# Layer norm, local attention, then six rotary attention and feed-forward layers

A Trainium2 kernel in raw Bass, and a series of changes to it. Each change is traced through the code, then its result is given.

The kernel normalises a [2048, 128] input, runs one local attention with 16 heads of width 8, adds the normalised result back, and then runs six layers of rotary local attention and a gated feed-forward. The rows form 16 tiles of 128, and the engines work on neighbouring tiles with buffers split by the parity of the tile or of the step, such as `ts_[:, r, :]`, `tsum[:, r, :]` and the PSUM pair `PJ`. In the layers the tensor engine projects into `PJ`, the scalar engine squares it, the vector engine forms the rotary products in `rotary`, and gpsimd raises the squared norm to the power -0.5 and scales the heads into `w_nat` in `rotate`. Counting semaphores such as `pj_act`, `n2_ready`, `pj_dve`, `pool_step` and `w_ready` order these steps, each wait being computed from the tile index. Between the large phases every compute engine posts `phase` from a drain in `end(eng)`, and `begin(eng, k)` waits for `4 * k`.

## The inputs

The reference program's inputs, by name, type and shape:

~~~text
L0_attn_x: float32 [2, 1024, 128]
L0_attn_W_attn: float32 [128, 384]
L0_attn_b_attn: float32 [384]
L0_attn_W_proj: float32 [128, 128]
L0_attn_b_proj: float32 [128]
L0_ffn_Wqkv: float32 [6, 128, 3072]
L0_ffn_q_scale: float32 [6, 64]
L0_ffn_k_scale: float32 [6, 64]
L0_ffn_Wo: float32 [6, 1024, 128]
L0_ffn_ln_g: float32 [6, 128]
L0_ffn_ln_b: float32 [6, 128]
L0_ffn_W1: float32 [6, 128, 682]
L0_ffn_b1: float32 [6, 682]
L0_ffn_W2: float32 [6, 341, 128]
L0_ffn_b2: float32 [6, 128]
~~~

## The kernel

This version passes the check below. Parts that the changes do not touch are left out, as marked.

~~~python
import concourse.bass as bass
from concourse import mybir
from contextlib import ExitStack
B, N, C, P = 2, 1024, 128, 128
TILES = B * N // P
PER_SEQ = N // P
DEPTH, HEADS, WIN = 6, 16, 32
D = 64
DA = C // HEADS
INNER = HEADS * D
FF = int(C * 4 * 2 / 3)
KEYS = WIN + P
HALF = P // 2
SPAN = HALF + WIN
FF_CHUNKS = [(0, 128), (128, 128), (256, FF - 256)]
CHUNKS = HEADS // 2
ROWS = 32
PER_ROW = ROWS // DA
SUPER = 4
SUPERS = TILES // SUPER
HB = 8 * D
PAR = 9
EPS = 1e-5
QK_AT, V_AT = [0, 1, 2, 4], [3, 5]
COLUMN = [0, INNER, HB, 2 * INNER, INNER + HB, 2 * INNER + HB]
def build(nc, x, Wa, ba, Wp, bp, Wqkv, Wo, scales, W1, W2, par, rope, ident, identb, mask, select, out):
    f32, f32r, bf16 = mybir.dt.float32, mybir.dt.float32r, mybir.dt.bfloat16
    ALU, ACT, AX = mybir.AluOpType, mybir.ActivationFunctionType, mybir.AxisListType
    ctx = ExitStack()
    with ctx:
        def sb(name, shape, dt=f32):
            return ctx.enter_context(nc.sbuf_tensor(name, shape, dt))
        def sem(name):
            return ctx.enter_context(nc.semaphore(name))
        x_nat = sb("x_nat", [P, TILES, C])
        nat2 = sb("nat2", [P, 2, TILES, C])
        y_nat, ln_nat = nat2[:, 0], nat2[:, 1]
        xA = sb("xA", [C, TILES + 1, P + 1])
        xB = sb("xB", [C, TILES + 1, P + 1])
# ... lines 40 to 57 left out
        def first_only(columns):
            at[0] += columns
            return vspace[:, at[0] - columns:at[0]]
        wa = first_only(3 * C)
        bias_p = first_only(C)
# ... lines 63 to 68 left out
        wqkv = flat2[:, 0:3 * INNER]
        sq = flat2[:, 3 * INNER:3 * INNER + 2 * HB].rearrange("p (r c) -> p r c", r=2)
        shared = sb("shared", [P, 2 * HEADS * KEYS])
        wqkv0 = shared[:, 0:3 * INNER]
        kEach = shared[:, 3 * INNER:3 * INNER + 2 * PER_ROW * KEYS].rearrange("p (a h k) -> p a h k", a=2, h=PER_ROW)
        follows = sb("follows", [P, TILES])
        half_neg = sb("half_neg", [P, TILES])
        xs = sb("xs", [C, 2, P], f32r)
        xs_lo = sb("xs_lo", [C, 2, P], f32r)
        n2 = sb("n2", [P, 2, 8])
        n2c = sb("n2c", [P, 2, 8])
        rn = sb("rn", [P, 2, 8])
        tc_ = sb("tc_", [P, 2, HB])
        ts_ = sb("ts_", [P, 2, HB])
        tsum = sb("tsum", [P, 2, HB])
        w_nat = sb("w_nat", [P, 2, HB])
        qT = sb("qT", [P, 2, 8, P])
        kT = sb("kT", [P, 2, 8, KEYS])
        v_nat = sb("v_nat", [P, 2, INNER])
# ... lines 88 to 100 left out
        hid = shared[:, 0:2 * 3 * SUPER * P].rearrange("p (a i q) -> p a i q", a=2, i=3)
        stats = sb("stats", [P, TILES, 6])
        mv = sb("mv", [P, TILES, 2])
        veps = sb("veps", [P, TILES])
        rstd = sb("rstd", [P, TILES])
        bank = [ctx.enter_context(nc.psum_tensor(f"bank{i}", [P, 512], f32)) for i in range(8)]
        PJ, SB, OB, YB = bank[0:2], bank[2:4], bank[5], bank[7]
        RING = {4: bank[4], 6: bank[6]}
        S1, QKV = (bank[2:4], bank[0:2]), bank[7]
        PROB1, PT1 = (prob[:, :, :], prob1), (pT[:, :, :], pT1)
        phase = sem("phase")
        x_in = [sem(f"x_in{s}") for s in range(SUPERS)]
        c_loaded = sem("c_loaded")
        scl_loaded, qkv_loaded, wo_loaded = sem("scl_loaded"), sem("qkv_loaded"), sem("wo_loaded")
        ffn_loaded = sem("ffn_loaded")
        edge = sem("edge")
        init_done = sem("init_done")
        rope_ready = sem("rope_ready")
        w_split, w_rest = sem("w_split"), sem("w_rest")
        n_eps, n_pow, n_norm, n_step = sem("n_eps"), sem("n_pow"), sem("n_norm"), sem("n_step")
        lnT_full, lnT_free = sem("lnT_full"), sem("lnT_free")
        a_bias, a_xs, a_pj = sem("a_bias"), sem("a_xs"), sem("a_pj")
        a_q, a_k, a_v, a_prev, a_keys = sem("a_q"), sem("a_k"), sem("a_v"), sem("a_prev"), sem("a_keys")
        a_s, a_max, a_p = sem("a_s"), sem("a_max"), sem("a_p")
        a_pt_full, a_pt_evac, a_pv = sem("a_pt_full"), sem("a_pt_evac"), sem("a_pv")
        a_seen, a_before = [sem("a_seen0"), sem("a_seen1")], [sem("a_before0"), sem("a_before1")]
        a_linv, a_o, a_ot_full, a_ot_evac = sem("a_linv"), sem("a_o"), sem("a_ot_full"), sem("a_ot_evac")
        a_wo, a_y = sem("a_wo"), sem("a_y")
        xs_ready, xs_rest = sem("xs_ready"), sem("xs_rest")
        pj_ready, pj_act, pj_dve = sem("pj_ready"), sem("pj_act"), sem("pj_dve")
        n2_ready, n2c_ready = sem("n2_ready"), sem("n2c_ready")
        pool_step, w_ready = sem("pool_step"), sem("w_ready")
        tp_full, tp_free, prev_ready = sem("tp_full"), sem("tp_free"), sem("prev_ready")
        s_ready, max_ready, p_ready = sem("s_ready"), sem("max_ready"), sem("p_ready")
        pt_full, pt_evac, pv_done = sem("pt_full"), sem("pt_evac"), sem("pv_done")
        v_seen = [sem("v_seen0"), sem("v_seen1")]
        v_prev = [sem("v_prev0"), sem("v_prev1")]
        linv_ready, o_evac = sem("linv_ready"), sem("o_evac")
        ot_full, ot_evac = sem("ot_full"), sem("ot_evac")
        wo_done, y_free = sem("wo_done"), sem("y_free")
        f_x, f_t1, f_st, f_eps, f_pow, f_xn, f_t2, f_xnT = (sem(n) for n in (
# ... lines 142 to 145 left out
        CONSTS = 16 * 9
        def at_least(eng, s, value):
            if not (isinstance(value, int) and value <= 0):
                eng.wait_ge(s, value)
        def begin(eng, k):
            at_least(eng, phase, 4 * k)
        def end(eng):
            eng.drain().then_inc(phase, 1)
        T1, T2, GATE, UP, DOWN = bank[0:2], bank[6], (bank[2], bank[4]), (bank[3], bank[5]), bank[7]
        def tiles(eng, tile, close, base):
            tile(base, 0, 0, True, False)
            tile(base + 1, 1, 1, False, False)
            with eng.Fori(1, TILES // 2 - 1) as i:
                tile(base + i * 2, i * 2, 0, False, False)
                tile(base + i * 2 + 1, i * 2 + 1, 1, False, False)
            tile(base + TILES - 2, TILES - 2, 0, False, False)
            tile(base + TILES - 1, TILES - 1, 1, False, True)
            close(base + TILES - 1, TILES - 1, 1)
        def layers(eng, layer):
            layer(0, False)
            with eng.Fori(1, DEPTH - 1) as l:
                layer(l, False)
            layer(DEPTH - 1, True)
        def seen(t, p):
            return t * 16 + (32 if p == 0 else 16)
        def prev_in(t, p):
            return t * 8 + (0 if p == 0 else 8)
        block = ctx.enter_context(nc.Block())
        @block.sync
        def _(eng):
# ... lines 176 to 179 left out
            for dst, src in ((idf[:, :], ident), (idb[:, :], identb), (wa, Wa), (wp, Wp),
                             (bias_c[:, :], ba), (bias_p, bp), (msk[:, :, :], mask),
                             (rope0[:, :, :, :], rope), (sel[:, :], select)):
                eng.dma_start(dst, src).then_inc(c_loaded, 16)
            def move_first(t, p, last=False):
                eng.wait_ge(a_v, t + 1)
# ... lines 186 to 234 left out
                    eng.dma_start(vec[:, :], par[l + 1, :, :]).then_inc(ffn_loaded, 16)
            for s in range(SUPERS):
                eng.wait_ge(out_ready, s + 1)
                eng.dma_start(out[s * SUPER * P:(s + 1) * SUPER * P, :].rearrange("(t p) c -> p t c", p=P),
                              x_nat[:, s * SUPER:(s + 1) * SUPER, :]).then_inc(out_stored, 16)
            eng.wait_ge(out_stored, 16 * SUPERS)
        @block.gpsimd
        def _(eng):
            def pow_norm(k, g):
                eng.wait_ge(n_eps, k * SUPERS + g + 1)
                nc.gpsimd.tensor_tensor(rstd[:, g * SUPER:(g + 1) * SUPER], veps[:, g * SUPER:(g + 1) * SUPER],
                                        half_neg[:, 0:SUPER], ALU.pow).then_inc(n_pow, 1)
            nc.gpsimd.memset(half_neg[:, :], -0.5).then_inc(init_done, 1)
            nc.gpsimd.memset(follows[:, :], 1.0).then_inc(init_done, 1)
            nc.gpsimd.memset(vw1[0:WIN, 0, 0, :], 0.0).then_inc(init_done, 1)
            nc.gpsimd.memset(xA[:, :, :], 0.0).then_inc(init_done, 1)
            eng.wait_ge(init_done, 4)
            nc.gpsimd.memset(follows[:, 0:TILES:PER_SEQ], 0.0).then_inc(init_done, 1)
            pow_norm(0, 0)
            pow_norm(0, 1)
            nc.gpsimd.memset(kT[:, :, :, :], 0.0).then_inc(init_done, 1)
            pow_norm(0, 2)
            pow_norm(0, 3)
            nc.gpsimd.memset(xB[:, :, :], 0.0).then_inc(init_done, 1)
            nc.gpsimd.memset(w_nat[:, :, :], 0.0).then_inc(init_done, 1)
            eng.wait_ge(init_done, 8)
            def rotate(q_idx):
                for j in range(4):
                    r, Q = j % 2, q_idx + j
                    eng.wait_ge(n2c_ready, Q + 1)
                    nc.gpsimd.tensor_tensor(rn[:, r, :], n2c[:, r, :], half_neg[:, 0:8], ALU.pow).then_inc(pool_step, 1)
                    eng.wait_ge(pj_dve, Q + 1)
                    nc.gpsimd.tensor_tensor(tsum[:, r, :], tc_[:, r, :], ts_[:, r, :], ALU.add).then_inc(pool_step, 1)
                    eng.wait_ge(pool_step, Q * 2 + 2)
                    at_least(eng, tp_full, Q - 1)
                    nc.gpsimd.tensor_tensor(
                        w_nat[:, r, :].rearrange("p (h d) -> p h d", d=D), tsum[:, r, :].rearrange("p (h d) -> p h d", d=D),
                        rn[:, r, :].rearrange("p (h o) -> p h o", o=1).to_broadcast([P, 8, D]), ALU.mult).then_inc(w_ready, 1)
            end(eng)
            begin(eng, 1)
            def split_keys(t, p):
                if isinstance(t, int) and t == 0:
# ... lines 277 to 279 left out
                at_least(eng, a_s, t * 2 - 2)
                nc.gpsimd.tensor_tensor(
                    kEach[:, p, :, :], kT[:, p, 0, :].rearrange("p (o k) -> p o k", o=1).to_broadcast([P, PER_ROW, KEYS]),
                    sel[:, :].rearrange("p (h o) -> p h o", o=1).to_broadcast([P, PER_ROW, KEYS]),
                    ALU.mult).then_inc(a_keys, 1)
            def tables(l):
                for k in range(4):
                    table(l, k)
            def table(l, k):
                eng.wait_ge(scl_loaded, (l + 1) * 16)
                nc.gpsimd.tensor_tensor(
                    ropeL[:, k, :, :].rearrange("p (b t) d -> p b (t d)", b=B),
                    rope0[:, k, :, :].rearrange("p (o t) d -> p o (t d)", o=1).to_broadcast([P, B, PER_SEQ * D]),
                    scl[:, k, :].rearrange("p (o d) -> p o d", o=1).to_broadcast([P, TILES, D]),
                    ALU.mult).then_inc(rope_ready, 1)
            def rest(l, k, first=False):
                eng.wait_ge(w_split, l * 3 + k + 1)
                cols = slice(k * INNER, (k + 1) * INNER)
                nc.gpsimd.tensor_tensor(w_lo[:, cols], (wqkv0 if first else wqkv)[:, cols], w_hi[:, cols].bitcast(f32),
                                        ALU.subtract).then_inc(w_rest, 1)
            for t in range(TILES):
                split_keys(t, t % 2)
                if t in (3, 5, 7, 9):
                    table(0, (t - 3) // 2)
                if t in (11, 13):
                    rest(0, (t - 11) // 2, True)
            rest(0, 2, True)
            end(eng)
            begin(eng, 2)
            for k in (1, 2):
                for g in range(SUPERS):
                    pow_norm(k, g)
            nc.gpsimd.memset(vw[0:WIN, 0, 0, :], 0.0).then_inc(init_done, 1)
            eng.wait_ge(init_done, 9)
            end(eng)
            begin(eng, 3)
            rotate(0)
            def layer(l, last):
                with eng.Fori(1, TILES) as n:
                    rotate((n + l * TILES) * 4)
                for s in range(SUPERS):
                    F = l * SUPERS + s
                    eng.wait_ge(f_eps, F + 1)
                    nc.gpsimd.tensor_tensor(rstd[:, 0:SUPER], veps[:, 0:SUPER], half_neg[:, 0:SUPER], ALU.pow
                                            ).then_inc(f_pow, 1)
                    if not last and s in (1, 2):
# ... lines 326 to 336 left out
        def _(eng):
            def lnT(k):
                for s in range(SUPERS):
                    K = k * SUPERS + s
                    eng.wait_ge(lnT_full, K + 1)
                    src = bank[s][:, :].rearrange("p (t q) -> p t q", t=SUPER)
                    tl = slice(s * SUPER, (s + 1) * SUPER)
                    nc.scalar.activation(xA[:, tl, 1:P + 1], src, ACT.Copy)
                    for j in range(SUPER):
                        n = s * SUPER + j + 1
                        if n % PER_SEQ:
                            nc.scalar.activation(xA[:, n, 0:1], src[:, j, P - 1:P], ACT.Copy)
            def copy_first(n, p):
                at_least(eng, a_pj, n - 1)
                nc.scalar.activation(xs0[:, p, :], xA[:, n, 1:P + 1], ACT.Copy).then_inc(a_xs, 1)
            def copy_input(n, p):
                lo = C // 2
                nc.scalar.activation(xs[0:lo, p, :], xA[0:lo, n, 1:P + 1], ACT.Copy).then_inc(xs_ready, 1)
                nc.scalar.activation(xs[lo:C, p, :], xA[lo:C, n, 0:P], ACT.Copy).then_inc(xs_ready, 1)
            def split(l, k, first=False):
                eng.wait_ge(qkv_loaded, (l + 1) * 16)
                if not first:
                    eng.wait_ge(pj_ready, l * (6 * TILES))
                cols = slice(k * INNER, (k + 1) * INNER)
                nc.scalar.activation(w_hi[:, cols], (wqkv0 if first else wqkv)[:, cols], ACT.Copy).then_inc(w_split, 1)
            def shifted(l, s):
                lo, tl = C // 2, slice(s * SUPER, (s + 1) * SUPER)
                eng.wait_ge(y_free, l * TILES + (s + 1) * SUPER)
                if s >= 2:
                    eng.wait_ge(edge, l + 1)
                    eng.wait_ge(f_t1, l * SUPERS + s - 1)
                nc.scalar.activation(xf[0:lo, s % 2, :, :], xB[0:lo, tl, 1:P + 1], ACT.Copy).then_inc(f_x, 1)
                nc.scalar.activation(xf[lo:C, s % 2, :, :], xB[lo:C, tl, 0:P], ACT.Copy).then_inc(f_x, 1)
            def qkv_first(t, p):
                eng.wait_ge(a_pj, t + 1)
# ... lines 372 to 381 left out
            def exps_first(t, p, G, b):
# ... lines 383 to 389 left out
                last.then_inc(a_p, 1)
            def heads_out_first(t):
                eng.wait_ge(a_ot_full, t + 1)
                at_least(eng, a_wo, t)
                nc.scalar.activation(oT[:, 0, 0:P], RING[4][:, 0:P], ACT.Identity, bias=bias_c[:, 2:3]).then_inc(a_ot_evac, 1)
# ... lines 395 to 403 left out
            def probs_out(t, G, b, at):
                eng.wait_ge(pt_full, t * 4 + (2 * G + b + 1))
                at_least(eng, pv_done, t * 2 + G)
                nc.scalar.activation(pT[:, 4 * b:4 * b + 4, :], RING[at][0:SPAN, :].rearrange("p (h q) -> p h q", h=4),
                                     ACT.Copy).then_inc(pt_evac, 1)
            def square(t, j, fresh=False):
                eng.wait_ge(pj_ready, t * 6 + (QK_AT[j] + 1))
                if not (fresh and j < 2):
                    at_least(eng, n2_ready, t * 4 + (j - 1))
                nc.scalar.activation(sq[:, j % 2, :], PJ[QK_AT[j] % 2][:, :], ACT.Square).then_inc(pj_act, 1)
            def values(t, p, j):
                eng.wait_ge(pj_ready, t * 6 + (V_AT[j] + 1))
                at_least(eng, v_seen[p], seen(t, p) - 32)
                at_least(eng, v_prev[1 - p], t * 8 - (0 if p == 0 else 8))
                nc.scalar.activation(v_nat[:, p, j * HB:(j + 1) * HB], PJ[V_AT[j] % 2][:, :], ACT.Copy).then_inc(pj_act, 1)
            def heads_out_T(t, G, at):
                eng.wait_ge(ot_full, t * 2 + (G + 1))
                at_least(eng, wo_done, t * 2 + (G - 1))
                nc.scalar.activation(oT[:, G, :], RING[at][:, :], ACT.Copy).then_inc(ot_evac, 1)
            def heads_T(t, p, j, at):
                eng.wait_ge(tp_full, t * 4 + (j + 1))
                at_least(eng, s_ready, t * 2 - 2)
                src = RING[at][:, :].rearrange("p (g q) -> p g q", g=4)
                g0 = 4 * (j // 2)
                dst = qT[:, p, g0:g0 + 4, :] if j % 2 == 0 else kT[:, p, g0:g0 + 4, WIN:KEYS]
                nc.scalar.activation(dst, src, ACT.Copy).then_inc(tp_free, 1)
            eng.wait_ge(init_done, 8)
            lnT(0)
            end(eng)
            begin(eng, 1)
            copy_first(0, 0)
            copy_first(1, 1)
            eng.wait_ge(a_bias, 1)
            qkv_first(0, 0)
            copy_first(2, 0)
            qkv_first(1, 1)
            exps_first(0, 0, 0, 0)
            def tile_first(t, n, p, opening, closing):
                ahead = not (isinstance(n, int) and n >= TILES - 2)
                exps_first(t, p, 0, 1)
                exps_first(t, p, 1, 0)
                exps_first(t, p, 1, 1)
                if ahead:
                    qkv_first(t + 2, p)
                    copy_first(n + 3, 1 - p)
                if isinstance(n, int) and n in (0, 1, TILES - 2):
                    split(0, min(n, 2), True)
                if not opening:
                    heads_out_first(t - 1)
                if not closing:
                    exps_first(t + 1, 1 - p, 0, 0)
# ... lines 455 to 459 left out
            begin(eng, 3)
            def start(t0, part):
                if part == 0:
                    copy_input(0, 0)
                    copy_input(1, 1)
                if part == 1:
                    square(t0, 0, True)
                    square(t0, 1, True)
                if part == 2:
                    square(t0, 2, True)
                    values(t0, 0, 0)
                if part == 3:
                    heads_T(t0, 0, 0, 6)
                    heads_T(t0, 0, 1, 4)
                    square(t0, 3, True)
                    values(t0, 0, 1)
            def layer(l, last):
# ... lines 477 to 513 left out
                def normed_T(s):
                    F = l * SUPERS + s
# ... lines 516 to 522 left out
                def gate(s, i):
# ... lines 524 to 528 left out
                    nc.scalar.activation(gl[0:m, r, :], GATE[r][0:m, :], ACT.Gelu,
                                         bias=vec[0:m, 5 + i:6 + i]).then_inc(f_act, 1)
                def close(t, n, p):
                    gate(0, 0)
                    heads_out_T(t, 1, 4)
# ... lines 534 to 561 left out
            for s in range(SUPERS):
                eng.wait_ge(lnT_full, 2 * SUPERS + s + 1)
                nc.scalar.activation(y_nat[:, s * SUPER:(s + 1) * SUPER, :],
                                     bank[s][:, :].rearrange("p (t q) -> p t q", t=SUPER), ACT.Copy
                                     ).then_inc(lnT_free, 1)
        @block.vector
        def _(eng):
            def settle(last):
                last.then_inc(n_step, 1)
                steps[0] += 1
                eng.wait_ge(n_step, steps[0])
            def moments(src, g):
                for n in range(g * SUPER, (g + 1) * SUPER):
                    last = nc.vector.bn_stats(stats[:, n, :], src[:, n, :])
                settle(last)
            def deviations(g):
                for n in range(g * SUPER, (g + 1) * SUPER):
                    last = nc.vector.bn_aggr(mv[:, n, :], stats[:, n, :])
                settle(last)
                gl4 = slice(g * SUPER, (g + 1) * SUPER)
                nc.vector.tensor_scalar(veps[:, gl4], mv[:, gl4, 1], EPS, None, ALU.add).then_inc(n_eps, 1)
            def normalise(src, k, g):
                eng.wait_ge(n_pow, k * SUPERS + g + 1)
                for n in range(g * SUPER, (g + 1) * SUPER):
                    last = nc.vector.tensor_scalar(ln_nat[:, n, :], src[:, n, :], mv[:, n, 0:1], rstd[:, n:n + 1],
                                                   ALU.subtract, ALU.mult)
                return last
            steps = [0]
            def maxima_first(t, p, G):
                for b in range(2):
                    eng.wait_ge(a_s, t * 2 + (G + 1))
                    nc.vector.tensor_reduce(nmax[:, p, 8 * G + 4 * b:8 * G + 4 * b + 4],
                                            S1[G][b][:, 0:4 * SPAN].rearrange("p (h k) -> p h k", h=4),
                                            AX.X, ALU.max, negate=True).then_inc(a_max, 1)
            def probs_first(t, G, b):
                eng.wait_ge(a_pt_full, t * 4 + (2 * G + b + 1))
                at_least(eng, a_pv, t * 2 + (G - 1))
                nc.vector.tensor_copy(PT1[G][:, 4 * b:4 * b + 4, :],
                                      RING[4 + 2 * b][0:SPAN, :].rearrange("p (h q) -> p h q", h=4)).then_inc(a_pt_evac, 1)
            def heads_out_first(t, p):
                eng.wait_ge(a_pv, t * 2 + 2)
                nc.vector.reciprocal(linv[:, p, :], lsum[:, p, :]).then_inc(a_linv, 1)
                eng.wait_ge(a_linv, t + 1)
                at_least(eng, a_ot_full, t)
                nc.vector.tensor_tensor(
                    o_nat[:, 0, 0:C].rearrange("p (h d) -> p h d", d=DA), OB[:, 0:C].rearrange("p (h d) -> p h d", d=DA),
                    linv[:, p, :].rearrange("p (h o) -> p h o", o=1).to_broadcast([P, HEADS, DA]),
                    ALU.mult).then_inc(a_o, 1)
            def residual_first(t, n):
                eng.wait_ge(a_wo, t + 1)
                nc.vector.tensor_tensor(y_nat[:, n, :], RING[6][:, 0:C], bias_p, ALU.add).then_inc(a_y, 1)
            def copy_prev_first(t, n, p):
                at_least(eng, a_k, t)
                at_least(eng, a_keys, t - 1)
                nc.vector.tensor_scalar(kT[:, p, 0, 0:WIN], kT[:, 1 - p, 0, P:KEYS], follows[:, bass.ds(n, 1)], None,
                                        ALU.mult).then_inc(a_prev, 1)
            def maxima(t, p, G):
                for b in range(2):
                    eng.wait_ge(s_ready, t * 2 + (G + 1))
                    nc.vector.tensor_reduce(nmax[:, p, 8 * G + 4 * b:8 * G + 4 * b + 4],
                                            SB[b][:, 0:4 * SPAN].rearrange("p (h k) -> p h k", h=4),
                                            AX.X, ALU.max, negate=True).then_inc(max_ready, 1)
            def heads_out(t, p, G):
                eng.wait_ge(pv_done, t * 2 + (G + 1))
# ... lines 626 to 628 left out
                nc.vector.tensor_tensor(
                    o_nat[:, G, :].rearrange("p (h d) -> p h d", d=D), OB[:, :].rearrange("p (h d) -> p h d", d=D),
                    linv[:, p, hs].rearrange("p (h o) -> p h o", o=1).to_broadcast([P, 8, D]),
                    ALU.mult).then_inc(o_evac, 1)
            def residual(t, n):
                eng.wait_ge(wo_done, t * 2 + 2)
                nc.vector.tensor_tensor(xB[:, n + 1, 0:1], YB[:, P - 1:P], xA[:, n, P:P + 1], ALU.add)
                nc.vector.tensor_tensor(xB[:, n, 1:P + 1], YB[:, 0:P], xA[:, n, 1:P + 1], ALU.add
                                        ).then_inc(y_free, 1)
            def copy_prev(t, n, p):
                at_least(eng, tp_free, t * 4)
                at_least(eng, s_ready, t * 2 - 2)
                nc.vector.tensor_scalar(kT[:, p, :, 0:WIN], kT[:, 1 - p, :, P:KEYS], follows[:, bass.ds(n, 1)], None,
                                        ALU.mult).then_inc(prev_ready, 1)
            def input_rest(t, n, p):
                eng.wait_ge(xs_ready, t * 2 + 2)
                for a, rows in ((1, slice(0, C // 2)), (0, slice(C // 2, C))):
                    nc.vector.tensor_tensor(xs_lo[rows, p, :], xA[rows, n, a:P + a], xs[rows, p, :].bitcast(f32),
                                            ALU.subtract).then_inc(xs_rest, 1)
            def rotary(t, n, j, fresh=False):
                Q, r, pj = t * 4 + j, j % 2, PJ[QK_AT[j] % 2]
                eng.wait_ge(pj_act, t * 6 + (QK_AT[j] + 1))
                if not (fresh and j < 2):
                    at_least(eng, w_ready, Q - 1)
                heads3 = "p (h d) -> p h d"
                nc.vector.tensor_reduce(n2[:, r, :], sq[:, r, :].rearrange(heads3, d=D), AX.X, ALU.add
                                        ).then_inc(n2_ready, 1)
                k = 2 * (j % 2)
                nc.vector.tensor_tensor(
                    tc_[:, r, :].rearrange(heads3, d=D), pj[:, :].rearrange(heads3, d=D),
                    ropeL[:, k, n, :].rearrange("p (o d) -> p o d", o=1).to_broadcast([P, 8, D]), ALU.mult)
                eng.wait_ge(n2_ready, Q + 1)
                nc.vector.tensor_scalar(n2c[:, r, :], n2[:, r, :], 1e-24, None, ALU.max).then_inc(n2c_ready, 1)
                for a in range(2):
                    lo, hi = a * (D // 2), (1 - a) * (D // 2)
                    last = nc.vector.tensor_tensor(
                        ts_[:, r, :].rearrange(heads3, d=D)[:, :, lo:lo + D // 2],
                        pj[:, :].rearrange(heads3, d=D)[:, :, hi:hi + D // 2],
                        ropeL[:, k + 1, n, lo:lo + D // 2].rearrange("p (o d) -> p o d", o=1
                                                                     ).to_broadcast([P, 8, D // 2]), ALU.mult)
                last.then_inc(pj_dve, 1)
            for g in range(SUPERS):
                eng.wait_ge(x_in[g], 16)
                moments(x_nat, g)
                deviations(g)
                if g:
                    normalise(x_nat, 0, g - 1).then_inc(n_norm, 1)
            normalise(x_nat, 0, SUPERS - 1).then_inc(n_norm, 1)
            end(eng)
            begin(eng, 1)
            eng.wait_ge(c_loaded, CONSTS)
            nc.vector.tensor_scalar(bias_q[:, :], bias_c[:, 0:1], DA ** -0.5, None, ALU.mult).then_inc(a_bias, 1)
            copy_prev_first(0, 0, 0)
            copy_prev_first(1, 1, 1)
            maxima_first(0, 0, 0)
            maxima_first(0, 0, 1)
            def tile_first(t, n, p, opening, closing):
                ahead = not (isinstance(n, int) and n >= TILES - 2)
                probs_first(t, 0, 0)
                if not opening:
                    heads_out_first(t - 1, 1 - p)
                if ahead:
                    copy_prev_first(t + 2, n + 2, p)
                probs_first(t, 0, 1)
                if not closing:
                    maxima_first(t + 1, 1 - p, 0)
                if not opening:
                    residual_first(t - 1, n - 1)
                if not closing:
                    maxima_first(t + 1, 1 - p, 1)
                if not opening:
                    eng.wait_ge(a_y, t)
                    nc.vector.bn_stats(stats[:, n - 1, :], y_nat[:, n - 1, :])
                probs_first(t, 1, 0)
                probs_first(t, 1, 1)
            def close(t, n, p):
                heads_out_first(t, p)
                residual_first(t, n)
                eng.wait_ge(a_y, t + 1)
                settle(nc.vector.bn_stats(stats[:, n, :], y_nat[:, n, :]))
            tiles(eng, tile_first, close, 0)
            end(eng)
            def add_up(g):
                g4 = slice(g * SUPER, (g + 1) * SUPER)
                settle(normalise(y_nat, 1, g))
                settle(nc.vector.tensor_tensor(x_nat[:, g4, :], x_nat[:, g4, :], ln_nat[:, g4, :], ALU.add))
                moments(x_nat, g)
                deviations(g)
            for g in range(SUPERS):
                deviations(g)
            for g in range(SUPERS):
                add_up(g)
                if g:
                    normalise(x_nat, 2, g - 1).then_inc(n_norm, 1)
            normalise(x_nat, 2, SUPERS - 1).then_inc(n_norm, 1)
            end(eng)
            begin(eng, 3)
            def start(l, part):
                t0 = l * TILES
                if part == 0:
                    input_rest(t0, 0, 0)
                    input_rest(t0 + 1, 1, 1)
                if part == 1:
                    eng.wait_ge(rope_ready, l * 4 + 4)
                    rotary(t0, 0, 0, True)
                if part == 2:
                    rotary(t0, 0, 1, True)
                if part == 3:
                    rotary(t0, 0, 2, True)
                if part == 4:
                    copy_prev(t0, 0, 0)
                if part == 5:
                    rotary(t0, 0, 3, True)
            def final_moments(g):
                eng.wait_ge(lnT_free, g + 1)
                moments(y_nat, g)
                deviations(g)
            def layer(l, last):
                t0 = l * TILES
                def norm_stats(s):
                    F = l * SUPERS + s
# ... lines 750 to 756 left out
                    eng.wait_ge(f_st, F + 1)
                    nc.vector.tensor_scalar(veps[:, 0:SUPER], mv[:, 0:SUPER, 1], EPS, None, ALU.add).then_inc(f_eps, 1)
                def norm(s):
                    F = l * SUPERS + s
# ... lines 761 to 767 left out
                def hidden(s, i):
                    m = FF_CHUNKS[i][1]
                    k, r = (l * SUPERS + s) * 3 + i, (s * 3 + i) % 2
                    eng.wait_ge(f_act, k + 1)
                    eng.wait_ge(f_up, k + 1)
                    nc.vector.scalar_tensor_tensor(hid[0:m, s % 2, i, :], UP[r][0:m, :], vec[0:m, 2 + i:3 + i],
                                                   gl[0:m, r, :], ALU.add, ALU.mult).then_inc(f_hid, 1)
                def output(s):
                    eng.wait_ge(f_down, l * SUPERS + s + 1)
# ... lines 777 to 780 left out
                    nc.vector.scalar_tensor_tensor(xA[:, t4, 1:P + 1], y4, vec[:, 8:9], xB[:, t4, 1:P + 1],
                                                   ALU.add, ALU.add).then_inc(f_out, 1)
                def tile(t, n, p, opening, closing):
                    maxima(t, p, 0)
# ... lines 785 to 802 left out
                    if not closing:
# ... lines 804 to 806 left out
                        rotary(t + 1, n + 1, 3)
                def close(t, n, p):
                    eng.wait_ge(y_free, t0 + PER_SEQ)
                    nc.vector.memset(xB[:, PER_SEQ, 0:1], 0.0).then_inc(edge, 1)
                    residual(t - 1, n - 1)
                    heads_out(t, p, 1)
                    residual(t, n)
# ... lines 814 to 847 left out
            def final_sum(g):
                g4 = slice(g * SUPER, (g + 1) * SUPER)
                settle(normalise(y_nat, 3, g))
                nc.vector.tensor_tensor(x_nat[:, g4, :], x_nat[:, g4, :], ln_nat[:, g4, :], ALU.add).then_inc(out_ready, 1)
            final_moments(2)
            final_sum(0)
# ... lines 854 to 857 left out
        def _(eng):
            def transposes(src, g):
                for j in range(SUPER):
                    last = nc.tensor.transpose(bank[g][:, j * P:(j + 1) * P], src(g * SUPER + j), idf[:, :])
                last.then_inc(lnT_full, 1)
            def transpose_norms(k):
                for g in range(SUPERS):
                    eng.wait_ge(n_norm, k * SUPERS + g + 1)
                    transposes(lambda n: ln_nat[:, n, :], g)
            def transpose_result(g):
                eng.wait_ge(f_out, (DEPTH - 1) * SUPERS + g + 1)
                transposes(lambda n: xA[:, n, 1:P + 1], g)
# ... lines 870 to 885 left out
            def transpose_probs_first(t, G, b):
                eng.wait_ge(a_p, t * 4 + (2 * G + b + 1))
                for i in range(4):
                    last = nc.tensor.transpose(RING[4 + 2 * b][0:SPAN, i * P:(i + 1) * P], PROB1[G][:, 4 * b + i, :], idf[:, :])
                last.then_inc(a_pt_full, 1)
# ... lines 891 to 904 left out
            def project_first(t, p):
                eng.wait_ge(a_xs, t + 1)
                at_least(eng, a_v, t)
                for k in range(2):
                    nc.tensor.matmul(QKV[:, k * P:(k + 1) * P], wa[:, k * C:(k + 1) * C], xs0[:, p, :], start=True, stop=True)
                nc.tensor.matmul(QKV[:, 2 * P:3 * P], xs0[:, p, :], wa[:, 2 * C:3 * C], start=True, stop=True
                                 ).then_inc(a_pj, 1)
            def transpose_out_first(t):
                eng.wait_ge(a_o, t + 1)
                nc.tensor.transpose(RING[4][:, 0:P], o_nat[:, 0, 0:C], idf[:, :]).then_inc(a_ot_full, 1)
            def project_out_first(t):
                eng.wait_ge(a_ot_evac, t + 1)
                nc.tensor.matmul(RING[6][:, 0:C], oT[:, 0, 0:P], wp, start=True, stop=True).then_inc(a_wo, 1)
            def tile_first(t, n, p, opening, closing):
                if not (isinstance(n, int) and n >= TILES - 2):
                    project_first(t + 2, p)
                at_least(eng, a_pt_evac, t * 4 - 1)
                transpose_probs_first(t, 0, 0)
                at_least(eng, a_pt_evac, t * 4)
                transpose_probs_first(t, 0, 1)
                if not opening:
                    weigh_first(t - 1, 1 - p, 1)
                if not closing:
                    scores_first(t + 1, n + 1, 1 - p, 0)
                if not opening:
                    eng.wait_ge(a_pt_evac, t * 4 + 1)
                    transpose_out_first(t - 1)
                if not closing:
                    scores_first(t + 1, n + 1, 1 - p, 1)
                if not opening:
                    eng.wait_ge(a_pt_evac, t * 4 + 2)
                    project_out_first(t - 1)
                weigh_first(t, p, 0)
                if opening:
                    eng.wait_ge(a_pt_evac, t * 4 + 1)
                else:
                    eng.wait_ge(a_ot_evac, t)
                transpose_probs_first(t, 1, 0)
                if opening:
                    eng.wait_ge(a_pt_evac, t * 4 + 2)
                else:
                    eng.wait_ge(a_y, t)
                transpose_probs_first(t, 1, 1)
            def close_first(t, n, p):
                weigh_first(t, p, 1)
                eng.wait_ge(a_pt_evac, t * 4 + 3)
                transpose_out_first(t)
                eng.wait_ge(a_pt_evac, t * 4 + 4)
                project_out_first(t)
# ... lines 954 to 970 left out
            def transpose_probs(t, G, b, at):
                eng.wait_ge(p_ready, t * 4 + (2 * G + b + 1))
                for i in range(4):
                    last = nc.tensor.transpose(RING[at][0:SPAN, i * P:(i + 1) * P], prob[:, 4 * b + i, :], idf[:, :])
                last.then_inc(pt_full, 1)
# ... lines 976 to 989 left out
            def project(t, p, x, fresh=False):
# ... lines 991 to 998 left out
                nc.tensor.matmul(PJ[x % 2][:, :], xs[:, p, :], rest, start=False, stop=False)
                nc.tensor.matmul(PJ[x % 2][:, :], xs_lo[:, p, :], hi, start=False, stop=True).then_inc(pj_ready, 1)
            def transpose_heads(t, j, at):
                eng.wait_ge(w_ready, t * 4 + (j + 1))
                for i in range(4):
                    last = nc.tensor.transpose(RING[at][:, i * P:(i + 1) * P], w_nat[:, j % 2, i * P:(i + 1) * P], idf[:, :])
                last.then_inc(tp_full, 1)
            def transpose_out(t, G, at):
                eng.wait_ge(o_evac, t * 2 + (G + 1))
                for i in range(4):
                    last = nc.tensor.transpose(RING[at][:, i * P:(i + 1) * P], o_nat[:, G, i * P:(i + 1) * P], idf[:, :])
                last.then_inc(ot_full, 1)
# ... lines 1011 to 1031 left out
            begin(eng, 3)
            def start(l, part):
                t0 = l * TILES
                if part == 0:
                    eng.wait_ge(w_rest, l * 3 + 3)
                    project(t0, 0, 0, True)
                    project(t0, 0, 1, True)
                if part == 1:
                    project(t0, 0, 2, True)
                    project(t0, 0, 3, True)
                if part == 2:
                    transpose_heads(t0, 0, 6)
                if part == 3:
                    transpose_heads(t0, 1, 4)
                    project(t0, 0, 4, True)
                    project(t0, 0, 5, True)
            def layer(l, last):
                t0 = l * TILES
                def transpose_in(s):
                    F = l * SUPERS + s
                    eng.wait_ge(f_x, F * 2 + 2)
                    for j in range(SUPER):
                        last = nc.tensor.transpose(T1[s % 2][:, j * C:(j + 1) * C], xf[:, s % 2, j, :], idf[:, :])
                    last.then_inc(f_t1, 1)
                def transpose_normed(s):
                    eng.wait_ge(f_xn, l * SUPERS + s + 1)
                    for j in range(SUPER):
                        last = nc.tensor.transpose(T2[:, j * P:(j + 1) * P], xn[:, j, :], idf[:, :])
                    last.then_inc(f_t2, 1)
# ... lines 1061 to 1073 left out
                def down(s):
                    F = l * SUPERS + s
# ... lines 1076 to 1083 left out
                def tile(t, n, p, opening, closing):
# ... lines 1085 to 1087 left out
                    if closing:
                        eng.wait_ge(pj_act, t * 6 + 6)
                        eng.wait_ge(pj_dve, t * 4 + 4)
                        transpose_in(0)
                    else:
# ... lines 1093 to 1104 left out
                    else:
                        project(t + 1, 1 - p, 1)
                    eng.wait_ge(tp_free, t * 4 + (2 if opening else 3))
                    transpose_heads(t, 3, 4)
                    if opening:
# ... lines 1110 to 1202 left out
    def bf16_bits(a):
        return (np.ascontiguousarray(a).view(np.uint32) >> 16).astype(np.uint16)
    return np.ascontiguousarray(rope), eye, bf16_bits(eye), bf16_bits(mask)
def kernel(L0_attn_x, L0_attn_W_attn, L0_attn_b_attn, L0_attn_W_proj, L0_attn_b_proj, L0_ffn_Wqkv, L0_ffn_q_scale,
# ... lines 1207 to 1210 left out
    A = np.ascontiguousarray
    rope, eye, eyeb, mask = _constants()
    def swap(s):
        return np.concatenate([s[:, D // 2:], s[:, :D // 2]], -1)
# ... lines 1215 to 1225 left out
    ins = {
# ... lines 1227 to 1230 left out
        "identity": eye, "identity_bf16": eyeb, "mask": mask, "select": np.tile(np.repeat(np.eye(PER_ROW, dtype=np.float32), DA, 0), (P // ROWS, 1)),
    }
    nc = bacc.Bacc("TRN2", target_bir_lowering=False, num_devices=1)
    aps = [nc.dram_tensor(k, a.shape, mybir.dt.from_np(a.dtype), kind="ExternalInput").ap() for k, a in ins.items()]
    out = nc.dram_tensor("out", (B * N, C), mybir.dt.float32, kind="ExternalOutput").ap()
# ... lines 1236 to 1239 left out
~~~

## The check

Each version is built for the chip and then run in the instruction-level simulator with its race detector on. The run must end, and the outputs must be finite and agree with the reference within bounds. A version can fail by a data race (a PSUM bank conflict among them), a semaphore race, a deadlock, NaN or inf, wrong values, a read of memory that it has not written, or a refusal by the build. The simulator fills memory that was never written with NaN and refuses most reads of bytes that still belong to an earlier tile.

## Change 1, to the kernel above

~~~diff
--- before.py
+++ after.py
@@ -21,6 +21,7 @@
 HB = 8 * D
 PAR = 9
 EPS = 1e-5
+SUMS = (1, 3)
 QK_AT, V_AT = [0, 1, 2, 4], [3, 5]
 COLUMN = [0, INNER, HB, 2 * INNER, INNER + HB, 2 * INNER + HB]
 def build(nc, x, Wa, ba, Wp, bp, Wqkv, Wo, scales, W1, W2, par, rope, ident, identb, mask, select, out):
@@ -75,7 +76,7 @@
         half_neg = sb("half_neg", [P, TILES])
         xs = sb("xs", [C, 2, P], f32r)
         xs_lo = sb("xs_lo", [C, 2, P], f32r)
-        n2 = sb("n2", [P, 2, 8])
+        n2 = sb("n2", [P, 2, 8, 2])
         n2c = sb("n2c", [P, 2, 8])
         rn = sb("rn", [P, 2, 8])
         tc_ = sb("tc_", [P, 2, HB])
@@ -129,6 +130,7 @@
         xs_ready, xs_rest = sem("xs_ready"), sem("xs_rest")
         pj_ready, pj_act, pj_dve = sem("pj_ready"), sem("pj_act"), sem("pj_dve")
         n2_ready, n2c_ready = sem("n2_ready"), sem("n2c_ready")
+        tc_done = sem("tc_done")
         pool_step, w_ready = sem("pool_step"), sem("w_ready")
         tp_full, tp_free, prev_ready = sem("tp_full"), sem("tp_free"), sem("prev_ready")
         s_ready, max_ready, p_ready = sem("s_ready"), sem("max_ready"), sem("p_ready")
@@ -257,14 +259,17 @@
             pow_norm(0, 3)
             nc.gpsimd.memset(xB[:, :, :], 0.0).then_inc(init_done, 1)
             nc.gpsimd.memset(w_nat[:, :, :], 0.0).then_inc(init_done, 1)
-            eng.wait_ge(init_done, 8)
+            nc.gpsimd.memset(n2[:, :, :, :], 1e-24).then_inc(init_done, 1)
+            eng.wait_ge(init_done, 9)
             def rotate(q_idx):
                 for j in range(4):
                     r, Q = j % 2, q_idx + j
                     eng.wait_ge(n2c_ready, Q + 1)
-                    nc.gpsimd.tensor_tensor(rn[:, r, :], n2c[:, r, :], half_neg[:, 0:8], ALU.pow).then_inc(pool_step, 1)
+                    nc.gpsimd.tensor_tensor(rn[:, r, :], n2c[:, r, :], half_neg[:, 0:8], ALU.pow
+                                            ).then_inc(pool_step, 2 if j in SUMS else 1)
                     eng.wait_ge(pj_dve, Q + 1)
-                    nc.gpsimd.tensor_tensor(tsum[:, r, :], tc_[:, r, :], ts_[:, r, :], ALU.add).then_inc(pool_step, 1)
+                    if j not in SUMS:
+                        nc.gpsimd.tensor_tensor(tsum[:, r, :], tc_[:, r, :], ts_[:, r, :], ALU.add).then_inc(pool_step, 1)
                     eng.wait_ge(pool_step, Q * 2 + 2)
                     at_least(eng, tp_full, Q - 1)
                     nc.gpsimd.tensor_tensor(
@@ -310,7 +315,7 @@
                 for g in range(SUPERS):
                     pow_norm(k, g)
             nc.gpsimd.memset(vw[0:WIN, 0, 0, :], 0.0).then_inc(init_done, 1)
-            eng.wait_ge(init_done, 9)
+            eng.wait_ge(init_done, 10)
             end(eng)
             begin(eng, 3)
             rotate(0)
@@ -427,7 +432,7 @@
                 g0 = 4 * (j // 2)
                 dst = qT[:, p, g0:g0 + 4, :] if j % 2 == 0 else kT[:, p, g0:g0 + 4, WIN:KEYS]
                 nc.scalar.activation(dst, src, ACT.Copy).then_inc(tp_free, 1)
-            eng.wait_ge(init_done, 8)
+            eng.wait_ge(init_done, 9)
             lnT(0)
             end(eng)
             begin(eng, 1)
@@ -651,22 +656,35 @@
                 if not (fresh and j < 2):
                     at_least(eng, w_ready, Q - 1)
                 heads3 = "p (h d) -> p h d"
-                nc.vector.tensor_reduce(n2[:, r, :], sq[:, r, :].rearrange(heads3, d=D), AX.X, ALU.add
+                nc.vector.tensor_reduce(n2[:, r, :, 0], sq[:, r, :].rearrange(heads3, d=D), AX.X, ALU.add
                                         ).then_inc(n2_ready, 1)
                 k = 2 * (j % 2)
-                nc.vector.tensor_tensor(
-                    tc_[:, r, :].rearrange(heads3, d=D), pj[:, :].rearrange(heads3, d=D),
-                    ropeL[:, k, n, :].rearrange("p (o d) -> p o d", o=1).to_broadcast([P, 8, D]), ALU.mult)
-                eng.wait_ge(n2_ready, Q + 1)
-                nc.vector.tensor_scalar(n2c[:, r, :], n2[:, r, :], 1e-24, None, ALU.max).then_inc(n2c_ready, 1)
-                for a in range(2):
-                    lo, hi = a * (D // 2), (1 - a) * (D // 2)
-                    last = nc.vector.tensor_tensor(
-                        ts_[:, r, :].rearrange(heads3, d=D)[:, :, lo:lo + D // 2],
-                        pj[:, :].rearrange(heads3, d=D)[:, :, hi:hi + D // 2],
-                        ropeL[:, k + 1, n, lo:lo + D // 2].rearrange("p (o d) -> p o d", o=1
-                                                                     ).to_broadcast([P, 8, D // 2]), ALU.mult)
-                last.then_inc(pj_dve, 1)
+                def by_cosine(dst):
+                    return nc.vector.tensor_tensor(
+                        dst.rearrange(heads3, d=D), pj[:, :].rearrange(heads3, d=D),
+                        ropeL[:, k, n, :].rearrange("p (o d) -> p o d", o=1).to_broadcast([P, 8, D]), ALU.mult)
+                def by_sine():
+                    for a in range(2):
+                        lo, hi = a * (D // 2), (1 - a) * (D // 2)
+                        last = nc.vector.tensor_tensor(
+                            ts_[:, r, :].rearrange(heads3, d=D)[:, :, lo:lo + D // 2],
+                            pj[:, :].rearrange(heads3, d=D)[:, :, hi:hi + D // 2],
+                            ropeL[:, k + 1, n, lo:lo + D // 2].rearrange("p (o d) -> p o d", o=1
+                                                                         ).to_broadcast([P, 8, D // 2]), ALU.mult)
+                    return last
+                def clamp():
+                    eng.wait_ge(n2_ready, Q + 1)
+                    nc.vector.tensor_reduce(n2c[:, r, :], n2[:, r, :, :], AX.X, ALU.max).then_inc(n2c_ready, 1)
+                if j in SUMS:
+                    by_sine()
+                    clamp()
+                    by_cosine(pj[:, :]).then_inc(tc_done, 1)
+                    eng.wait_ge(tc_done, t * len(SUMS) + (SUMS.index(j) + 1))
+                    nc.vector.tensor_tensor(tsum[:, r, :], pj[:, :], ts_[:, r, :], ALU.add).then_inc(pj_dve, 1)
+                else:
+                    by_cosine(tc_[:, r, :])
+                    clamp()
+                    by_sine().then_inc(pj_dve, 1)
             for g in range(SUPERS):
                 eng.wait_ge(x_in[g], 16)
                 moments(x_nat, g)
~~~

The change pads n2 with a memset 1e-24 column, clamps by a max-reduce, and for j in SUMS moves the rotary sum to the vector engine, with the cosine product written in place into pj. Two things are to be checked: whether by_sine's accesses to pj and ts_ are ordered before by_cosine and the tsum add that follow, and whether pool_step still reaches Q * 2 + 2 only after rn is written.

For j = 1 `pj` is `PJ[QK_AT[1] % 2]`, bank[1]. `by_sine()` issues two multiplies that read it and write `ts_[:, 1, :]`, and neither carries an increment. `clamp()` waits for `n2_ready` at `Q + 1`, which the reduce into `n2[:, r, :, 0]` posts, and that reduce stands before both multiplies. `by_cosine(pj[:, :])` then overwrites all 512 columns with no further wait.

So only the vector instructions up to the reduce are known to be complete, and the write to bank[1] is unordered against the sine reads of it. The Trainium skill, page "VectorE: DVE Perf Modes", says that the flush between two vector instructions is not a data-visibility fence; the harm it measures is for a read after a write, while here the detector's rule is broken. `ts_` is covered: the `tsum` add waits for `tc_done`, posted later on the same FIFO queue.

In `rotate` the pow posts 2 for j in SUMS, otherwise pow and add post 1 each. Every Q adds 2, so `Q * 2 + 2` includes the write of `rn`. The race on `pj` decides.

Verdict: it fails with a data race.

Result: the version failed with a data race.

~~~text
RaceCondition: Single-core race (core 0)
WRITE(bank1) without proper synchronization with prior op READ(bank1) which is DVE instruction #364, but this WRITE is only synchronized with DVE instructions through #363.
Prior Instruction I-4084 : DVE TensorTensor out=[dt.float32@ts__set+512:[[1024, 128], [64, 8], [1, 32]]] in=[dt.float32@bank1_set+32:[[512, 128], [64, 8], [1, 32]], dt.float32@ropeL_set+3072:[[4096, 128], [0, 8], [1, 32]]] op=AluOpType.mult 
Current Instruction I-4088 : DVE TensorTensor out=[dt.float32@bank1_set:[[512, 128], [1, 512]]] in=[dt.float32@bank1_set:[[512, 128], [1, 512]], dt.float32@ropeL_set+2048:[[4096, 128], [0, 8], [1, 64]]] op=AluOpType.mult  update:S[tc_done]++1
~~~

## Change 2, to the kernel above

~~~diff
--- before.py
+++ after.py
@@ -75,7 +75,7 @@
         half_neg = sb("half_neg", [P, TILES])
         xs = sb("xs", [C, 2, P], f32r)
         xs_lo = sb("xs_lo", [C, 2, P], f32r)
-        n2 = sb("n2", [P, 2, 8])
+        n2 = sb("n2", [P, 2, 8, 2])
         n2c = sb("n2c", [P, 2, 8])
         rn = sb("rn", [P, 2, 8])
         tc_ = sb("tc_", [P, 2, HB])
@@ -257,7 +257,8 @@
             pow_norm(0, 3)
             nc.gpsimd.memset(xB[:, :, :], 0.0).then_inc(init_done, 1)
             nc.gpsimd.memset(w_nat[:, :, :], 0.0).then_inc(init_done, 1)
-            eng.wait_ge(init_done, 8)
+            nc.gpsimd.memset(n2[:, :, :, :], 1e-24).then_inc(init_done, 1)
+            eng.wait_ge(init_done, 9)
             def rotate(q_idx):
                 for j in range(4):
                     r, Q = j % 2, q_idx + j
@@ -427,7 +428,7 @@
                 g0 = 4 * (j // 2)
                 dst = qT[:, p, g0:g0 + 4, :] if j % 2 == 0 else kT[:, p, g0:g0 + 4, WIN:KEYS]
                 nc.scalar.activation(dst, src, ACT.Copy).then_inc(tp_free, 1)
-            eng.wait_ge(init_done, 8)
+            eng.wait_ge(init_done, 9)
             lnT(0)
             end(eng)
             begin(eng, 1)
@@ -651,14 +652,14 @@
                 if not (fresh and j < 2):
                     at_least(eng, w_ready, Q - 1)
                 heads3 = "p (h d) -> p h d"
-                nc.vector.tensor_reduce(n2[:, r, :], sq[:, r, :].rearrange(heads3, d=D), AX.X, ALU.add
+                nc.vector.tensor_reduce(n2[:, r, :, 0], sq[:, r, :].rearrange(heads3, d=D), AX.X, ALU.add
                                         ).then_inc(n2_ready, 1)
                 k = 2 * (j % 2)
                 nc.vector.tensor_tensor(
                     tc_[:, r, :].rearrange(heads3, d=D), pj[:, :].rearrange(heads3, d=D),
                     ropeL[:, k, n, :].rearrange("p (o d) -> p o d", o=1).to_broadcast([P, 8, D]), ALU.mult)
                 eng.wait_ge(n2_ready, Q + 1)
-                nc.vector.tensor_scalar(n2c[:, r, :], n2[:, r, :], 1e-24, None, ALU.max).then_inc(n2c_ready, 1)
+                nc.vector.tensor_reduce(n2c[:, r, :], n2[:, r, :, :], AX.X, ALU.max).then_inc(n2c_ready, 1)
                 for a in range(2):
                     lo, hi = a * (D // 2), (1 - a) * (D // 2)
                     last = nc.vector.tensor_tensor(
~~~

The change gives n2 a second column, filled once by a gpsimd memset with 1e-24, and replaces the clamp in rotary by a max-reduce over the two columns. Two things are to be checked: whether the memset of vw is complete before its readers, with the later gpsimd wait on init_done left at 9, and whether n2[:, r, :, 1] still holds 1e-24 at every clamp.

Nine increments of `init_done` come from the memsets of `half_neg`, `follows`, `vw1`, `xA`, the strided `follows`, `kT`, `xB`, `w_nat` and `n2`; the memset of `vw` is the tenth. The later `eng.wait_ge(init_done, 9)` is therefore met without it. The next line is `end(eng)`, which posts `phase` from a drain, and the Trainium skill, page "PSUM — Partial Sum Buffer", states that a drain waits for the engine to go fully idle. `begin(eng, 3)` asks for 12, three drains from each of four engines, so the layers start with `vw` zeroed.

The memset of `n2` is covered by gpsimd's first wait at 9, which precedes its first `end(eng)`; the vector engine passes `begin(eng, 1)` only at `phase` 4. After that `rotary` writes `n2[:, r, :, 0]` alone, so column 1 keeps 1e-24. The clamp waits for `n2_ready` at `Q + 1` and takes the maximum of the pair, the value that the scalar maximum gave.

The scalar wait at 9 closes no circle: before the `n2` memset gpsimd waits for `n_eps`, posted by the vector engine after waits on `x_in`, `n_step` and `n_pow`.

Verdict: it passes the check.

Result: the version passed the check.

## Change 3, on top of change 2

~~~diff
--- before.py
+++ after.py
@@ -21,6 +21,7 @@
 HB = 8 * D
 PAR = 9
 EPS = 1e-5
+SUMS = (1, 3)
 QK_AT, V_AT = [0, 1, 2, 4], [3, 5]
 COLUMN = [0, INNER, HB, 2 * INNER, INNER + HB, 2 * INNER + HB]
 def build(nc, x, Wa, ba, Wp, bp, Wqkv, Wo, scales, W1, W2, par, rope, ident, identb, mask, select, out):
@@ -129,6 +130,7 @@
         xs_ready, xs_rest = sem("xs_ready"), sem("xs_rest")
         pj_ready, pj_act, pj_dve = sem("pj_ready"), sem("pj_act"), sem("pj_dve")
         n2_ready, n2c_ready = sem("n2_ready"), sem("n2c_ready")
+        ts_done, tc_done = sem("ts_done"), sem("tc_done")
         pool_step, w_ready = sem("pool_step"), sem("w_ready")
         tp_full, tp_free, prev_ready = sem("tp_full"), sem("tp_free"), sem("prev_ready")
         s_ready, max_ready, p_ready = sem("s_ready"), sem("max_ready"), sem("p_ready")
@@ -263,9 +265,11 @@
                 for j in range(4):
                     r, Q = j % 2, q_idx + j
                     eng.wait_ge(n2c_ready, Q + 1)
-                    nc.gpsimd.tensor_tensor(rn[:, r, :], n2c[:, r, :], half_neg[:, 0:8], ALU.pow).then_inc(pool_step, 1)
+                    nc.gpsimd.tensor_tensor(rn[:, r, :], n2c[:, r, :], half_neg[:, 0:8], ALU.pow
+                                            ).then_inc(pool_step, 2 if j in SUMS else 1)
                     eng.wait_ge(pj_dve, Q + 1)
-                    nc.gpsimd.tensor_tensor(tsum[:, r, :], tc_[:, r, :], ts_[:, r, :], ALU.add).then_inc(pool_step, 1)
+                    if j not in SUMS:
+                        nc.gpsimd.tensor_tensor(tsum[:, r, :], tc_[:, r, :], ts_[:, r, :], ALU.add).then_inc(pool_step, 1)
                     eng.wait_ge(pool_step, Q * 2 + 2)
                     at_least(eng, tp_full, Q - 1)
                     nc.gpsimd.tensor_tensor(
@@ -311,7 +315,7 @@
                 for g in range(SUPERS):
                     pow_norm(k, g)
             nc.gpsimd.memset(vw[0:WIN, 0, 0, :], 0.0).then_inc(init_done, 1)
-            eng.wait_ge(init_done, 9)
+            eng.wait_ge(init_done, 10)
             end(eng)
             begin(eng, 3)
             rotate(0)
@@ -655,19 +659,33 @@
                 nc.vector.tensor_reduce(n2[:, r, :, 0], sq[:, r, :].rearrange(heads3, d=D), AX.X, ALU.add
                                         ).then_inc(n2_ready, 1)
                 k = 2 * (j % 2)
-                nc.vector.tensor_tensor(
-                    tc_[:, r, :].rearrange(heads3, d=D), pj[:, :].rearrange(heads3, d=D),
-                    ropeL[:, k, n, :].rearrange("p (o d) -> p o d", o=1).to_broadcast([P, 8, D]), ALU.mult)
-                eng.wait_ge(n2_ready, Q + 1)
-                nc.vector.tensor_reduce(n2c[:, r, :], n2[:, r, :, :], AX.X, ALU.max).then_inc(n2c_ready, 1)
-                for a in range(2):
-                    lo, hi = a * (D // 2), (1 - a) * (D // 2)
-                    last = nc.vector.tensor_tensor(
-                        ts_[:, r, :].rearrange(heads3, d=D)[:, :, lo:lo + D // 2],
-                        pj[:, :].rearrange(heads3, d=D)[:, :, hi:hi + D // 2],
-                        ropeL[:, k + 1, n, lo:lo + D // 2].rearrange("p (o d) -> p o d", o=1
-                                                                     ).to_broadcast([P, 8, D // 2]), ALU.mult)
-                last.then_inc(pj_dve, 1)
+                def by_cosine(dst):
+                    return nc.vector.tensor_tensor(
+                        dst.rearrange(heads3, d=D), pj[:, :].rearrange(heads3, d=D),
+                        ropeL[:, k, n, :].rearrange("p (o d) -> p o d", o=1).to_broadcast([P, 8, D]), ALU.mult)
+                def by_sine():
+                    for a in range(2):
+                        lo, hi = a * (D // 2), (1 - a) * (D // 2)
+                        last = nc.vector.tensor_tensor(
+                            ts_[:, r, :].rearrange(heads3, d=D)[:, :, lo:lo + D // 2],
+                            pj[:, :].rearrange(heads3, d=D)[:, :, hi:hi + D // 2],
+                            ropeL[:, k + 1, n, lo:lo + D // 2].rearrange("p (o d) -> p o d", o=1
+                                                                         ).to_broadcast([P, 8, D // 2]), ALU.mult)
+                    return last
+                def clamp():
+                    eng.wait_ge(n2_ready, Q + 1)
+                    nc.vector.tensor_reduce(n2c[:, r, :], n2[:, r, :, :], AX.X, ALU.max).then_inc(n2c_ready, 1)
+                if j in SUMS:
+                    by_sine().then_inc(ts_done, 1)
+                    clamp()
+                    eng.wait_ge(ts_done, t * len(SUMS) + (SUMS.index(j) + 1))
+                    by_cosine(pj[:, :]).then_inc(tc_done, 1)
+                    eng.wait_ge(tc_done, t * len(SUMS) + (SUMS.index(j) + 1))
+                    nc.vector.tensor_tensor(tsum[:, r, :], pj[:, :], ts_[:, r, :], ALU.add).then_inc(pj_dve, 1)
+                else:
+                    by_cosine(tc_[:, r, :])
+                    clamp()
+                    by_sine().then_inc(pj_dve, 1)
             for g in range(SUPERS):
                 eng.wait_ge(x_in[g], 16)
                 moments(x_nat, g)
~~~

For j in SUMS the change moves the rotary sum from gpsimd to the vector engine, which writes the cosine product in place into pj and adds ts_ into tsum, and it raises one init_done wait to 10. Two things are to be checked: whether ts_done and tc_done order every access to pj and ts_ in rotary, and whether tsum[:, r, :] is rewritten only after rotate has read it.

For j = 1 and j = 3 the second sine multiply posts `ts_done`, and the first stands before it on the FIFO vector queue. Each tile adds two posts, so `t * len(SUMS) + (SUMS.index(j) + 1)` is 2t + 1 and 2t + 2, exactly the count including this step. The cosine product thus overwrites `pj` after the sine reads, and `tc_done` with the same count holds the add until `pj` is written. The scalar engine's square has read `pj` before the `pj_act` wait opens. The add, the last reader, posts `pj_dve`.

`rotate` multiplies `tsum[:, 1, :]` after `pj_dve` at `Q + 1`, which the add posts; its pow posts 2, so `pool_step` reaches `Q * 2 + 2`. The next write of that half is at Q + 2, where `rotary` first waits for `w_ready` at Q + 1, posted by the multiply at Q. A fresh j = 1 skips this wait: in layer 0 nothing has read the half, and later its projection follows `transpose_heads(t, 3, 4)` of the layer before, which waited for `w_ready` at 4t + 4.

Nine memsets plus that of `vw` make the 10.

Verdict: it passes the check.

Result: the version passed the check.
